# A change to a kernel

A Trainium2 kernel in Tile for eight cores. Each change is traced through the code before it is run; then its result is given, and at the end why.

## The reference

~~~python
import numpy as np
import jax
import jax.numpy as jnp
def _softmax(x, axis=-1):
    return jax.nn.softmax(x, axis=axis)
def _gelu(x):
    return jax.nn.gelu(x, approximate=True)
def _silu(x):
    return jax.nn.silu(x)
def _sigmoid(x):
    return jax.nn.sigmoid(x)
def _layernorm(x, axis=-1, eps=1e-05):
    m = jnp.mean(x, axis=axis, keepdims=True)
    v = jnp.var(x, axis=axis, keepdims=True)
    return (x - m) / jnp.sqrt(v + eps)
def _scatter_add(tgt, idx, src, axis=0):
    return tgt.at[idx].add(src)
def _segment_sum(src, seg, n):
    return jax.ops.segment_sum(src, seg, n)
kernel_name = 'mk_adaln_ffn_d1_seqx_r8_f84b39'
def setup_float32(seed: int=0):
    np.random.seed(seed)
    _w = jnp.asarray
    def _rec_inputs():
        import jax
        import jax.numpy as jnp
        _rk = jax.random.key(0)
        x = -8.015e-05 + 0.9999 * jax.random.normal(jax.random.fold_in(_rk, 1), (16, 128, 256), jnp.float32)
        _lenS = 128 - jax.random.randint(jax.random.fold_in(_rk, 7), (16,), 0, max(1, 128 // 4) + 1, jnp.int32)
        _lenS2 = 128 - jax.random.randint(jax.random.fold_in(_rk, 8), (16,), 0, max(1, 128 // 4) + 1, jnp.int32)
        cond_1024 = 0.00191187 + 0.999416 * jax.random.normal(jax.random.fold_in(_rk, 11), (16, 128), jnp.float32)
        return (x, cond_1024)
    x, cond_1024 = _rec_inputs()
    def _L0_cond_setup():
        import jax, jax.numpy as jnp
        import numpy as np
        B, N, V_DIM, Q_DIM = (32, 100, 256, 128)
        key = jax.random.key(0)
        k1, k2, k3, k4 = jax.random.split(key, 4)
        v = jax.random.normal(k1, (B, N, V_DIM), dtype=jnp.float32)
        q = jax.random.normal(k2, (B, Q_DIM), dtype=jnp.float32)
        W3 = jax.random.normal(k3, (Q_DIM, V_DIM), dtype=jnp.float32) * (1.0 / np.sqrt(Q_DIM))
        b3 = jnp.zeros((V_DIM,), dtype=jnp.float32)
        W2 = jax.random.normal(k4, (V_DIM, V_DIM), dtype=jnp.float32) * (1.0 / np.sqrt(V_DIM))
        b2 = jnp.zeros((V_DIM,), dtype=jnp.float32)
        return {'v': v, 'q': q, 'W3': W3, 'b3': b3, 'W2': W2, 'b2': b2}
    _L0_cond_all = _L0_cond_setup()
    _L0_cond_in = {k: v for k, v in _L0_cond_all.items() if k in ('W3', 'b3', 'W2', 'b2')}
    del _L0_cond_all
    def _L0_ffn_setup():
        import jax, jax.numpy as jnp
        import numpy as np
        EPS = 1e-05
        def _act_quant(x):
            scale = 127.0 / jnp.clip(jnp.max(jnp.abs(x), axis=-1, keepdims=True), EPS)
            return jnp.clip(jnp.round(x * scale), -128.0, 127.0) / scale
        def _weight_quant(w):
            scale = 1.0 / jnp.clip(jnp.mean(jnp.abs(w)), EPS)
            return jnp.clip(jnp.round(w * scale), -1.0, 1.0) / scale
        def _bitlinear(x, w):
            xq = x + jax.lax.stop_gradient(_act_quant(x) - x)
            wq = w + jax.lax.stop_gradient(_weight_quant(w) - w)
            return jnp.einsum('bsd,hd->bsh', xq, wq)
        key = jax.random.key(0)
        k1, k2, k3 = jax.random.split(key, 3)
        B, S, D, H = (4, 512, 256, 1024)
        x = jax.random.normal(k1, (B, S, D), dtype=jnp.float32)
        w1 = jax.random.normal(k2, (H, D), dtype=jnp.float32) * (1.0 / np.sqrt(D))
        w2 = jax.random.normal(k3, (D, H), dtype=jnp.float32) * (1.0 / np.sqrt(H))
        return {'x': x, 'w1': w1, 'w2': w2}
    _L0_ffn_all = _L0_ffn_setup()
    _L0_ffn_in = {k: v for k, v in _L0_ffn_all.items() if k in ('w1', 'w2')}
    del _L0_ffn_all
    return {'x': x, 'cond_1024': cond_1024, 'L0_cond_W3': _L0_cond_in['W3'], 'L0_cond_b3': _L0_cond_in['b3'], 'L0_cond_W2': _L0_cond_in['W2'], 'L0_cond_b2': _L0_cond_in['b2'], 'L0_ffn_w1': _L0_ffn_in['w1'], 'L0_ffn_w2': _L0_ffn_in['w2']}
def reference_float32(x, cond_1024, L0_cond_W3, L0_cond_b3, L0_cond_W2, L0_cond_b2, L0_ffn_w1, L0_ffn_w2):
    import jax
    import jax.numpy as jnp
    def _L0_cond_ref(v, q, W3, b3, W2, b2):
        import jax, jax.numpy as jnp
        import numpy as np
        B, N, V_DIM, Q_DIM = (32, 100, 256, 128)
        q_emb = jax.nn.relu(q @ W3 + b3)
        n = v.shape[1]
        v_sum = jnp.sum(v, axis=1, keepdims=True)
        x = (n * v + v_sum) * q_emb[:, None, :]
        return jax.nn.relu(x @ W2 + b2)
    def _L0_ffn_ref(x, w1, w2):
        import jax, jax.numpy as jnp
        import numpy as np
        EPS = 1e-05
        def _act_quant(x):
            scale = 127.0 / jnp.clip(jnp.max(jnp.abs(x), axis=-1, keepdims=True), EPS)
            return jnp.clip(jnp.round(x * scale), -128.0, 127.0) / scale
        def _weight_quant(w):
            scale = 1.0 / jnp.clip(jnp.mean(jnp.abs(w)), EPS)
            return jnp.clip(jnp.round(w * scale), -1.0, 1.0) / scale
        def _bitlinear(x, w):
            xq = x + jax.lax.stop_gradient(_act_quant(x) - x)
            wq = w + jax.lax.stop_gradient(_weight_quant(w) - w)
            return jnp.einsum('bsd,hd->bsh', xq, wq)
        h = _bitlinear(x, w1)
        h = jax.nn.gelu(h)
        return _bitlinear(h, w2)
    x = x + _L0_ffn_ref(_L0_cond_ref(x, cond_1024, L0_cond_W3, L0_cond_b3, L0_cond_W2, L0_cond_b2), L0_ffn_w1, L0_ffn_w2)
    return x
_drawn_inputs = setup_float32
def setup_float32(seed=0):
    import zlib
    import numpy as np
    out = dict(_drawn_inputs(seed))
    spreads = {'L0_cond_b3': (0.0, 0.1), 'L0_cond_b2': (0.0, 0.1)}
    factors = {}
    for name, (base, spread) in spreads.items():
        noise = np.random.default_rng([zlib.crc32(name.encode()), seed]).standard_normal(out[name].shape)
        drawn = base * np.exp(spread * noise) if base else spread * noise
        out[name] = jnp.asarray(drawn.astype(out[name].dtype))
    for name, factor in factors.items():
        out[name] = (out[name] * factor).astype(out[name].dtype)
    return out
def setup_inputs():
    return {k: jnp.asarray(v).astype(jnp.bfloat16) for k, v in setup_float32(0).items()}
def reference(**inputs):
    out = reference_float32(**{k: v.astype(jnp.float32) for k, v in inputs.items()})
    return jax.tree.map(lambda v: v.astype(jnp.bfloat16), out)
~~~

## The kernel

This version passes the check below.

~~~python
from concourse import bass, mybir
from concourse.libnrt import PhysicalAddress, logical_to_physical_core_id
from concourse.replica_groups import get_dma_mask_from_physical
F32 = mybir.dt.float32
BF = mybir.dt.bfloat16
FP16 = mybir.dt.float16
I16 = mybir.dt.int16
ALU = mybir.AluOpType
ACT = mybir.ActivationFunctionType
AX = mybir.AxisListType
ENG = mybir.EngineType
EPS = 1e-5
GROUPS = [list(range(8))]
SHARD = ("core_a", "core_b", "hbm")
def input_shard_spec():
    return {
        "x": (SHARD, None, None),
        "cond_1024": (SHARD, None),
        "L0_ffn_w1": (SHARD, None),
        "L0_ffn_w2": (None, SHARD),
    }
def kernel(tc, ins, outs):
    nc = tc.nc
    x, cond = ins["x"], ins["cond_1024"]
    W3, b3, W2, b2 = ins["L0_cond_W3"], ins["L0_cond_b3"], ins["L0_cond_W2"], ins["L0_cond_b2"]
    w1, w2 = ins["L0_ffn_w1"], ins["L0_ffn_w2"]
    out = outs[0]
    V, S, G, T, P = nc.vector, nc.scalar, nc.gpsimd, nc.tensor, nc.sync
    with (
        tc.tile_pool(name="sb", bufs=1) as sb,
        tc.tile_pool(name="ps", bufs=1, space=bass.MemoryType.PSUM) as ps,
    ):
        def sbt(shape, dt, name):
            return sb.tile(shape, dt, name=name)
        def bank(shape, dt, name, n):
            return ps.tile(shape, dt, name=name, tag=f"b{n}", bufs=1)
        recv1 = sbt([128, 8], F32, "recv1")
        recv2 = sbt([128, 8], F32, "recv2")
        w1r = [sbt([128, 8, 128], BF, f"w1r{n}") for n in range(2)]
        w1T = [sbt([128, 8, 128], BF, f"w1T{n}") for n in range(2)]
        w2T = sbt([128, 8, 256], BF, "w2T")
        every = [sbt([128, 8, 256], BF, f"every{t}") for t in range(2)]
        ov = out[:, :, :].rearrange("(r t) p d -> t p r d", t=2)
        with (
            tc.manual_schedule(engines={ENG.PE, ENG.Activation, ENG.DVE, ENG.Pool, ENG.SP}),
            tc.collective(
                replica_groups=GROUPS,
                shared_outs=[recv1[:], recv2[:], w1r[0][:], w1r[1][:], w2T[:], every[0][:], every[1][:]],
                sems=8,
            ) as cc,
        ):
            s_m1, s_m2, s_a, s_b, s_w2, *s_o = cc.sems
            w1s = sbt([128, 256], BF, "w1s")
            w2s = sbt([128, 2, 128], BF, "w2s")
            xs = sbt([128, 2, 256], BF, "xs")
            w2c = sbt([128, 2, 256], BF, "w2c")
            w3 = sbt([128, 256], BF, "w3")
            cT = sbt([128, 2], BF, "cT")
            b3T = sbt([128, 2], BF, "b3T")
            ones = sbt([128, 128], BF, "ones")
            V.memset(ones[:], 1.0)
            b2r = sbt([128, 256], BF, "b2r")
            V.memset(b2r[:], 0.0)
            P.dma_start(out=w1s[:], in_=w1[:, :])
            P.dma_start(out=xs[:], in_=x[:, :, :].rearrange("t p d -> p t d"))
            P.dma_start(out=w3[:], in_=W3[:, :])
            P.dma_start(out=cT[:], in_=cond[:, :].rearrange("t p -> p t"))
            P.dma_start(out=b3T[:], in_=b3[:].rearrange("(k p) -> p k", p=128))
            P.dma_start(out=b2r[0:1, :], in_=b2[:].rearrange("(a b) -> a b", a=1))
            P.dma_start(out=w2s[:], in_=w2[:, :].rearrange("(i p) h -> p i h", p=128))
            S.preload_act_table(ACT.Gelu_apprx_tanh)
            ident = sbt([128, 128], BF, "ident")
            G.affine_select(out=ident[:], in_=ones[:], compare_op=ALU.is_equal, fill=0.0,
                            base=0, pattern=[[-1, 128]], channel_multiplier=1)
            G.dma_start(out=w2c[:], in_=W2[:, :].rearrange("(k p) d -> p k d", p=128))
            onesN = sbt([128, 128], F32, "onesN")
            V.memset(onesN[:], 1.0 / 262144.0)
            floor = sbt([128, 8], F32, "floor")
            V.memset(floor[:, 0:7], -1.0)
            V.memset(floor[:, 7:8], EPS)
            frac = sbt([128, 5], F32, "frac")
            V.memset(frac[:, 0:4], 1.0)
            V.memset(frac[:, 4:5], 1.0 / 127.0)
            mm = sbt([128, 128], BF, "mm")
            V.tensor_scalar(mm[:], ident[:], 128.0, 1.0, ALU.mult, ALU.add)
            identh = sbt([128, 128], FP16, "identh")
            V.tensor_copy(identh[:], ident[:])
            dum = bank([128, 128], F32, "dum", 6)
            def bcast(dst, src, sem):
                cc.remote_dma_broadcast_einops(dst, src, remote_sem=sem, repeat="R p f -> S p R f")
            def warm(n):
                for _ in range(n):
                    T.matmul(dum[:, 0:128], lhsT=ones[:], rhs=ones[:], start=True, stop=True)
            acc1 = sbt([128, 1], F32, "acc1")
            acc2 = sbt([128, 1], F32, "acc2")
            V.tensor_reduce(acc1[:], w1s[:], AX.X, ALU.add, apply_absolute_value=True)
            cc.remote_dma_broadcast_einops(recv1[:].rearrange("p (r f) -> p r f", f=1), acc1[:], remote_sem=s_m1, repeat="R p f -> S p R f")
            cc.wait_inc(s_m1, 16, acquire=[recv1[:]])
            pw1 = [bank([128, 2, 64], BF, f"pw1{n}", 1 + n) for n in range(2)]
            px = [bank([128, 2, 128], F32, f"px{k}", 3 + k) for k in range(2)]
            pq = [bank([128, 2], F32, f"pq{k}", 5 + 2 * k) for k in range(2)]
            wo = [sbt([128, 2, 64], BF, f"wo{n}") for n in range(2)]
            warm(17)
            for n in range(2):
                for k in range(2):
                    T.transpose(pw1[n][:, k, :], w1s[n * 64:n * 64 + 64, k * 128:(k + 1) * 128],
                                ident[n * 64:n * 64 + 64, n * 64:n * 64 + 64])
            for n in (1, 0):
                S.activation(wo[n][:], pw1[n][:], ACT.Copy)
            bcast(w1r[0][:], wo[0][:].rearrange("p k h -> p (k h)"), s_a)
            cc.wait_inc(s_a, 16, acquire=[w1r[0][:]])
            bcast(w1r[1][:], wo[1][:].rearrange("p k h -> p (k h)"), s_b)
            cc.wait_inc(s_b, 16, acquire=[w1r[1][:]])
            warm(3)
            for t in range(2):
                for k in range(2):
                    T.matmul(px[k][:, t, :], lhsT=xs[:, t, k * 128:(k + 1) * 128], rhs=mm[:], start=True, stop=True)
            for k in range(2):
                T.matmul(pq[k][:], lhsT=w3[:, k * 128:(k + 1) * 128], rhs=cT[:], start=True, stop=True)
            warm(5)
            qe = [sbt([128, 2], F32, f"qe{k}") for k in range(2)]
            V.tensor_scalar(qe[0][:], pq[0][:], b3T[:, 0:1], 0.0, ALU.add, ALU.max)
            S.activation(qe[1][:], pq[1][:], ACT.Relu, bias=b3T[:, 1:2])
            xq = sbt([128, 2, 2, 128], BF, "xq")
            for t in range(2):
                V.tensor_scalar(xq[:, t, 0, :], px[0][:, t, :], qe[0][:, t:t + 1], None, ALU.mult)
                S.activation(xq[:, t, 1, :], px[1][:, t, :], ACT.Copy, scale=qe[1][:, t:t + 1])
            py = [bank([128, 256], F32, f"py{t}", 6 * t) for t in range(2)]
            pw2 = bank([128, 256], BF, "pw2", 2)
            p1 = bank([128, 2, 8], F32, "p1", 7)
            m1 = [sbt([128, 1], F32, f"m1{t}") for t in range(2)]
            r1 = [sbt([128, 1], F32, f"r1{t}") for t in range(2)]
            sc1 = [sbt([128, 1], F32, f"sc1{t}") for t in range(2)]
            yb = [sbt([128, 256], BF, f"yb{t}") for t in range(2)]
            yqT = sbt([128, 2, 2, 128], BF, "yqT")
            junk = [sbt([128, 256], BF, f"junk{t}") for t in range(2)]
            pyT = [bank([128, 2, 128], BF, f"pyT{t}", 3 + t) for t in range(2)]
            th = [sbt([128, 8], F32, f"th{i}") for i in range(2)]
            mean1, mean2 = th[0][:, 7:8], th[1][:, 7:8]
            rw = [sbt([128, 1], F32, f"rw{i}") for i in range(2)]
            wi = [sbt([128, 8, 128], I16, f"wi{n}") for n in range(2)]
            absw2 = sbt([128, 256], BF, "absw2")
            w2r = sbt([128, 256], BF, "w2r")
            w2i = sbt([128, 256], I16, "w2i")
            w2p = sbt([128, 256], BF, "w2p")
            def ymm(t):
                T.matmul(py[t][:], lhsT=ones[:], rhs=b2r[:], start=True, stop=False)
                for k in range(2):
                    T.matmul(py[t][:], lhsT=xq[:, t, k, :], rhs=w2c[:, k, :], start=False, stop=(k == 1))
            def wmean(i, recv):
                T.matmul(p1[:, i, :], lhsT=onesN[:], rhs=recv[:], start=True, stop=True)
            def wscan(i):
                V.tensor_tensor_scan(th[i][:], p1[:, i, :], floor[:], 0.0, ALU.add, ALU.max)
            def wrec(i):
                V.reciprocal(rw[i][:], th[i][:, 7:8])
            def kh(w, k):
                return w[:, :, k * 64:(k + 1) * 64]
            def yred(t):
                V.tensor_scalar(junk[t][:], py[t][:], 1.0 / 127.0, EPS / 127.0, ALU.mult, ALU.max, accum_out=m1[t][:])
            def ytr(t):
                for k in range(2):
                    T.transpose(pyT[t][:, k, :], yb[t][:, k * 128:(k + 1) * 128], ident[:])
            def yev(t):
                V.tensor_scalar(yqT[:, t, :, :], pyT[t][:], 128.0, 128.0, ALU.max, ALU.subtract)
            def yact(t):
                S.activation(yb[t][:], py[t][:], ACT.Copy, scale=r1[t][:], bias=128.0)
            T.matmul(py[0][:], lhsT=ones[:], rhs=b2r[:], start=True, stop=False)
            for k in range(2):
                T.matmul(py[0][:], lhsT=xq[:, 0, k, :], rhs=w2c[:, k, :], start=False, stop=(k == 1))
            wmean(0, recv1)
            ymm(1)
            S.activation(absw2[:], w2s[:].rearrange("p i h -> p (i h)"), ACT.Abs, accum_out=acc2[:])
            bcast(recv2[:].rearrange("p (r f) -> p r f", f=1), acc2[:], s_m2)
            cc.wait_inc(s_m2, 16, acquire=[recv2[:]])
            for i in range(2):
                T.transpose(pw2[:, i * 128:(i + 1) * 128], w2s[:, i, :], ident[:])
            dum = bank([128, 128], F32, "dum2", 5)
            warm(8)
            yred(0)
            wscan(0)
            V.reciprocal(r1[0][:], m1[0][:])
            wrec(0)
            yact(0)
            ytr(0)
            wmean(1, recv2)
            yred(1)
            V.tensor_scalar(kh(wi[0], 0), kh(w1r[0], 0), rw[0][:], 1.0, ALU.mult, ALU.min)
            V.tensor_tensor(sc1[0][:], m1[0][:], mean1, ALU.mult)
            V.reciprocal(r1[1][:], m1[1][:])
            V.tensor_scalar(kh(w1T[0], 0), kh(wi[0], 0), 1.0, -1.0, ALU.min, ALU.max)
            G.tensor_scalar(kh(wi[0], 1), kh(w1r[0], 1), rw[0][:], 0.0, ALU.mult, ALU.add)
            G.tensor_scalar(kh(wi[1], 0), kh(w1r[1], 0), rw[0][:], 0.0, ALU.mult, ALU.add)
            S.activation(kh(wi[1], 1), kh(w1r[1], 1), ACT.Copy, scale=rw[0][:])
            yact(1)
            S.activation(w2r[:], pw2[:], ACT.Copy)
            yev(0)
            V.tensor_scalar(kh(w1T[0], 1), kh(wi[0], 1), 1.0, -1.0, ALU.min, ALU.max)
            V.tensor_scalar(kh(w1T[1], 1), kh(wi[1], 1), 1.0, -1.0, ALU.min, ALU.max)
            wscan(1)
            V.tensor_scalar(kh(w1T[1], 0), kh(wi[1], 0), 1.0, -1.0, ALU.min, ALU.max)
            wrec(1)
            G.tensor_scalar(sc1[1][:], m1[1][:], mean1, 1.0, ALU.mult, ALU.mult)
            G.tensor_scalar(w2i[:], w2r[:], rw[1][:], 0.0, ALU.mult, ALU.add)
            g = [sbt([128, 8, 128], F32, f"g{t}") for t in range(2)]
            nm = (2, 5)
            m2 = [sbt([128, nm[t]], F32, f"m2{t}") for t in range(2)]
            s2 = [sbt([128, nm[t]], F32, f"s2{t}") for t in range(2)]
            r2 = [sbt([128, 1], F32, f"r2{t}") for t in range(2)]
            sc2 = [sbt([128, 1], F32, f"sc2{t}") for t in range(2)]
            hq = [sbt([128, 8, 128], FP16, f"hq{t}") for t in range(2)]
            hqT = [sbt([128, 8, 128], BF, f"hqT{t}") for t in range(2)]
            phb = {(0, 0): 1, (0, 1): 5, (1, 0): 6, (1, 1): 7}
            pob = {(0, 0): 2, (0, 1): 0, (1, 0): 6, (1, 1): 7}
            pT, po = {}, {}
            def ffn1(t, n):
                ph = bank([128, 8, 64], F32, f"ph{t}{n}", phb[t, n])
                for i, k in enumerate((n, 1 - n)):
                    T.matmul(ph[:], lhsT=yqT[:, t, k, :], rhs=w1T[n][:, :, k * 64:(k + 1) * 64], start=(i == 0), stop=(i == 1))
                S.activation(g[t][:, :, n * 64:(n + 1) * 64], ph[:], ACT.Gelu_apprx_tanh, scale=sc1[t][:])
            def hmax(t, n, i, a=0, b=8):
                V.tensor_reduce(m2[t][:, i:i + 1], g[t][:, a:b, n * 64:(n + 1) * 64], AX.XY, ALU.max, apply_absolute_value=True)
            def last(t):
                return s2[t][:, nm[t] - 1:nm[t]]
            def hscan(t):
                V.tensor_tensor_scan(s2[t][:], m2[t][:], frac[:, 5 - nm[t]:], EPS, ALU.max, ALU.mult)
            def hrec(t):
                V.reciprocal(r2[t][:], last(t))
            def oscale(t):
                V.tensor_tensor(sc2[t][:], last(t), mean2, ALU.mult)
            def quant(e, t, a, b):
                e.tensor_scalar(hq[t][:, a:b, :], g[t][:, a:b, :], r2[t][:], 1536.0, ALU.mult, ALU.add)
            def quant_s(t, a, b):
                S.activation(hq[t][:, a:b, :], g[t][:, a:b, :], ACT.Copy, scale=r2[t][:], bias=1536.0)
            def tr(t, a, n, b):
                pT[t, a] = bank([128, n, 128], FP16, f"pT{t}{a}", b)
                for c in range(n):
                    T.transpose(pT[t, a][:, c, :], hq[t][:, a + c, :], identh[:])
            def ev(t, a, n=2):
                V.tensor_scalar(hqT[t][:, a:a + n, :], pT[t, a][:], 1536.0, None, ALU.subtract)
            def ev_s(t, a, n=2):
                S.activation(hqT[t][:, a:a + n, :], pT[t, a][:], ACT.Copy, bias=-1536.0)
            border = [[2, 3, 4, 5, 0, 1, 6, 7], [0, 1, 6, 7, 2, 3, 4, 5]]
            def mm2(t, a, b, h):
                if a == 0:
                    po[t, h] = bank([128, 128], F32, f"po{t}{h}", pob[t, h])
                for i in range(a, b):
                    c = border[t][i]
                    T.matmul(po[t, h][:], lhsT=hqT[t][:, c, :], rhs=w2T[:, c, h * 128:(h + 1) * 128], start=(i == 0), stop=(i == 7))
            def outp(t, h):
                n = slice(h * 128, h * 128 + 128)
                V.scalar_tensor_tensor(every[t][:, 0, n], po[t, h][:], sc2[t][:], xs[:, t, n], ALU.mult, ALU.add)
            ffn1(0, 0)
            ytr(1)
            ffn1(0, 1)
            yev(1)
            V.tensor_scalar(w2p[:], w2i[:], 1.0, -1.0, ALU.min, ALU.max)
            bcast(w2T[:], w2p[:], s_w2)
            cc.wait_inc(s_w2, 16, acquire=[w2T[:]])
            ffn1(1, 0)
            ffn1(1, 1)
            hmax(0, 0, 0)
            hmax(0, 1, 1)
            hmax(1, 0, 0, 0, 1)
            hscan(0)
            hmax(1, 0, 1, 1, 2)
            hrec(0)
            hmax(1, 0, 2, 2, 3)
            quant(V, 0, 2, 4)
            quant(G, 0, 0, 2)
            quant_s(0, 4, 6)
            quant_s(0, 6, 8)
            dum = bank([128, 128], F32, "dum3", 0)
            warm(6)
            for a, b in ((2, 4), (4, 1), (0, 3), (6, 5)):
                tr(0, a, 2, b)
            hmax(1, 0, 3, 3, 8)
            hmax(1, 1, 4)
            ev_s(0, 2)
            ev_s(0, 4)
            ev(0, 0)
            ev_s(0, 6)
            hscan(1)
            oscale(0)
            hrec(1)
            quant(V, 1, 0, 2)
            quant_s(1, 2, 5)
            quant(G, 1, 6, 8)
            mm2(0, 0, 2, 0)
            mm2(0, 0, 2, 1)
            mm2(0, 2, 8, 0)
            outp(0, 0)
            quant(V, 1, 5, 6)
            mm2(0, 2, 8, 1)
            for a, n, b in ((0, 1, 4), (1, 1, 1), (6, 2, 3), (2, 2, 5), (4, 2, 2)):
                tr(1, a, n, b)
            outp(0, 1)
            ev_s(1, 0, 1)
            ev_s(1, 1, 1)
            ev(1, 6)
            ev_s(1, 2)
            ev(1, 4)
            oscale(1)
            mm2(1, 0, 1, 0)
            mm2(1, 0, 1, 1)
            mm2(1, 1, 2, 0)
            mm2(1, 1, 2, 1)
            mm2(1, 2, 8, 0)
            outp(1, 0)
            mm2(1, 2, 8, 1)
            outp(1, 1)
            for arm in tc.SwitchCoreId([ENG.Pool, ENG.SP]):
                rank = arm.logical % 8
                base = arm.logical - rank
                root = logical_to_physical_core_id(base, arm.node_id_4)
                pa = PhysicalAddress.from_phys(root, node_id=arm.node_id_4)
                masks = [0] + [
                    get_dma_mask_from_physical(logical_to_physical_core_id(base + r, arm.node_id_4), root)
                    for r in range(1, 8)]
                incs = [bin(m).count("1") for m in masks]
                near = [r for r in range(1, 8) if incs[r] == 16]
                far = [r for r in range(1, 8) if incs[r] != 16]
                cuts = [near[:2], near[2:] + far[:2], far[2:]]
                sems = [s_m1, s_m2, s_a] + s_o
                parts = [(t, sems[3 * t + i], rs) for t in range(2) for i, rs in enumerate(cuts)]
                def store(t, rs, q=P):
                    while rs:
                        n = 1
                        while n < len(rs) and rs[n] - rs[n - 1] == rs[1] - rs[0]:
                            n += 1
                        sl = slice(rs[0], rs[n - 1] + 1, rs[1] - rs[0] if n > 1 else 1)
                        q.dma_start(out=ov[t][:, sl, :], in_=every[t][:, sl, :])
                        rs = rs[n:]
                if rank == 0:
                    for h in range(2):
                        n = slice(h * 128, h * 128 + 128)
                        P.dma_start(out=ov[0][:, 0:1, n], in_=every[0][:, 0:1, n])
                    store(1, [0], G)
                    for i, (t, sem, rs) in enumerate(parts):
                        cc.wait_inc(sem, (1 if rs == cuts[2] else 2) * sum(incs[r] for r in rs), acquire=[every[t][:, r, :] for r in rs])
                        store(t, sorted(rs))
                else:
                    for t in range(2):
                        sem = [p[1] for p in parts if p[0] == t and rank in p[2]][0]
                        for n in ([slice(0, 256)] if rank in cuts[2] else [slice(0, 128), slice(128, 256)]):
                            cc.remote_dma(every[t][:, rank, n], every[t][:, 0, n], remote_sem=sem,
                                          pid=pa.pnc, routing_id=pa.rid, dma_engine_mask=masks[rank])
~~~

## The check

Each version is built for the chip and then run in the instruction-level simulator with its race detector on. The run must end, and the outputs must be finite and agree with the reference within bounds. A version can fail by a data race, a semaphore race, a deadlock, NaN or inf, wrong values, a read of memory that it has not written, or a refusal by the build. The simulator fills memory that was never written with NaN and refuses most reads of bytes that still belong to an earlier tile. Tile gives a tile its slot at its first write; tiles of one tag take their slots in the order in which the code first writes them, while other ready work may be reordered; a deadlock over slots is found when the kernel is built.

## Change 1, to the kernel above

~~~diff
--- before.py
+++ after.py
@@ -253,7 +253,7 @@
             ytr(1)
             ffn1(0, 1)
             yev(1)
-            V.tensor_scalar(w2p[:], w2i[:], 1.0, -1.0, ALU.min, ALU.max)
+            G.tensor_scalar(w2p[:], w2i[:], 1.0, None, ALU.min)
             bcast(w2T[:], w2p[:], s_w2)
             cc.wait_inc(s_w2, 16, acquire=[w2T[:]])
             ffn1(1, 0)
~~~

### Trace

1. The diff has one hunk. `V.tensor_scalar(w2p[:], w2i[:], 1.0, -1.0, ALU.min, ALU.max)` becomes `G.tensor_scalar(w2p[:], w2i[:], 1.0, None, ALU.min)`. It touches w2p (SBUF, [128, 256] BF), w2i (SBUF, [128, 256] I16), and through the broadcast w2T and s_w2. The engine moves from Vector to GpSimd, and the second operation `ALU.max` with -1.0 is gone. No PSUM bank, tag, shape or index changes.

2. Is the new operand set legal for GpSimd? Input w2i and output w2p are both in SBUF, so the rule that GpSimd cannot touch PSUM is not met. Reading int16 and writing bf16 in a tensor_scalar on G mirrors the dtype change made by `G.tensor_scalar(w2i[:], w2r[:], rw[1][:], 0.0, ALU.mult, ALU.add)` in the other direction. The one-operation form with `None` occurs on V in `ev`; on G, nothing printed shows a builder objection. Integers up to single digits are exact in fp32 and bf16. The operand side gives no refusal.

3. Who writes w2i before the read? `G.tensor_scalar(w2i[:], ...)` on Pool, the immediately preceding Pool instruction apart from anything Pool does for bcast. The Trainium skill's GPSIMD page warns that successive Pool instructions are not a barrier between the Q7 cores, and that a read of partitions written by a different core is unsafe. Here core k writes and reads partitions 16k to 16k+15 in both instructions, with the same layout [128, 256]. The read therefore stays within the partitions of its own core. Besides, Tile derives the dependency from the tile accesses and generates the semaphore.

4. Who reads w2p? `bcast(w2T[:], w2p[:], s_w2)` directly after it in the code. Before the change it depended on a Vector write; now it depends on a Pool write to the same whole tile. `cc.wait_inc(s_w2, 16, acquire=[w2T[:]])` is unchanged, and s_w2 still has one broadcast and one wait. No semaphore count moves.

5. Can the Pool order form a cycle? Pool holds these `tensor_scalar` instructions, in order: wi[0] upper half, wi[1] lower half, sc1[1], w2i, now w2p, later quant(G, 0, 0, 2) and quant(G, 1, 6, 8). The w2p instruction needs only w2i. w2i needs w2r (Scalar, from pw2) and rw[1] (Vector, from wrec(1)), both issued ahead. The Vector queue merely loses an instruction between yev(1) and hmax(0, 0, 0). No cycle appears.

6. Is the dropped lower clip supplied elsewhere? The reference computes `jnp.clip(jnp.round(w * scale), -1.0, 1.0) / scale`. Follow w2: w2s is transposed into pw2; `S.activation(w2r[:], pw2[:], ACT.Copy)` copies it; w2i = w2r * rw[1] + 0.0 converts to int16 with no bound; w2p = min(w2i, 1.0). Afterwards w2T is the matmul operand directly: `rhs=w2T[:, c, h * 128:(h + 1) * 128]`. No max with -1 stands on this path. For w1, by contrast, each w1T half still gets `1.0, -1.0, ALU.min, ALU.max`.

7. Do values below -1 occur? w2 is normal with deviation 1/32. The mean absolute value is about 0.798/32 = 0.0249, so rw[1] is about 40. An element w = -0.05 (z = -1.6) gives -2.0 and stays -2 instead of -1. Rounding below -1 needs w/mean < -1.5, that is z < -1.2, about 11.5 percent of elements. z < -2.0 gives -3, and z < -2.8 gives -4. A range this ordinary cannot be missed by the drawn inputs.

8. How large is the effect? For each output column 1024 weights are summed, roughly 118 of them too negative by 1 or more, averaging a shift near -0.14 per weight. Correct weights have rms near 0.74. GELU outputs are mostly nonnegative, so the shifts add with the same sign: about 1024 * 0.14 * mean(h), against about 0.74 * 32 * rms(h) for the proper sum. The shift is several times larger than the proper value's usual size. The conditioning stage multiplies by n = 128, so the FFN term is far above the residual x and the error is not hidden.

9. Does the scale repair or overflow anything? sc2 uses mean2 and the activation maximum only; it ignores the range of w2p. All values remain small integers and finite sums, so no NaN or inf arises.

10. Weighing: ordering, semaphores, legality and space close. The missing lower bound is certain on every schedule and corrupts every output column. The forecast is a run that ends with finite but wrong values.

Verdict before the run: it gives wrong values (chance of passing: 2 in 100).

### Result

The version gave wrong values.

~~~text
AssertionError: relative error 3.286805e+00 > 2e-2
assert 3.2868051325447327 < 0.02
~~~

## Trying a fix

Step 6 found this fault: the new `w2p` line lost `ALU.max` with -1.0. The relative error 3.2868 against 2e-2 fits step 8's several-fold shift. A repair can bound `w2i` below; its own line has an idle `ALU.add` of 0.0, so the one-operation `w2p` line stays.

~~~diff
--- before.py
+++ after.py
@@ -201,5 +201,5 @@
             wrec(1)
             G.tensor_scalar(sc1[1][:], m1[1][:], mean1, 1.0, ALU.mult, ALU.mult)
-            G.tensor_scalar(w2i[:], w2r[:], rw[1][:], 0.0, ALU.mult, ALU.add)
+            G.tensor_scalar(w2i[:], w2r[:], rw[1][:], -1.0, ALU.mult, ALU.max)
             g = [sbt([128, 8, 128], F32, f"g{t}") for t in range(2)]
             nm = (2, 5)
~~~

The product is bounded at -1.0 before the int16 conversion, which keeps -1 exact and rounds the rest as before; `min` with 1.0 then gives -1, 0 or 1, as the reference does. Buffers, engines, dependencies and semaphore counts stay. The remaining risk is a Pool refusal of `ALU.mult` with `ALU.max`, or a schedule fault that the wrong values hid. The second looks small, because the failing version already ran to its comparison. Chance of passing: 94 in 100.

The patched version passed the check.

The pass confirms that a lower bound ahead of the int16 conversion is enough, and that the build takes `ALU.mult` with `ALU.max` on GpSimd; the patched version was not run on a chip. The patch cures the fault: every weight now ends as -1, 0 or 1. It adds no ordering and gives up nothing of the change, whose `w2p` line stays as written. The w1 path already has both bounds.

## Why change 1 failed

The deciding rule comes from the reference: a rounded weight is held to both -1.0 and 1.0, and both bounds must act somewhere on the way to the matmul. A bound at an integer may act before or after the rounding with the same result. Before the change, `1.0, -1.0, ALU.min, ALU.max` on the w2p line supplied both. A chip would be harmed too, since the instruction itself omits the bound.

The trace in hindsight. The forecast was right. Step 6 decided it, by following w2i to the matmul and finding no maximum with -1. Step 8 is false in "Correct weights have rms near 0.74": a weight is nonzero for |z| above about 0.40, a share of about 0.69, so the rms is about 0.83. The estimate still gives a shift about three times the proper sum. Step 2 left open whether the builder takes the one-operation form on G; the wrong-values result shows that it does, and in the patched version the same line passes.

To carry over. When a two-operation clip is cut to one operation, follow the value both ways, from its producer to the matmul, for the missing bound. Then estimate how many of the drawn weights exceed it, and whether their errors share a sign.
